# A change to a kernel

A Trainium2 kernel in raw Bass. Each change is traced through the code before it is run; then its result is given, and at the end why.

## The inputs

From the reference program:

~~~python
kernel_name = 'mk_cond_seq_d4_seqx_r4_fd4b12'
~~~

The reference program's inputs, by name, type and shape:

~~~text
x: float32 [8, 512, 256]
cond_256: float32 [8, 64]
L0_cond_attn_gamma_w: float32 [256, 64]
L0_cond_attn_beta_w: float32 [256, 64]
L0_cond_W_q: float32 [256, 256]
L0_cond_W_k: float32 [256, 256]
L0_cond_W_v: float32 [256, 256]
L0_cond_W_o: float32 [256, 256]
L0_cond_attn_alpha_w: float32 [256, 64]
L0_cond_ffn_gamma_w: float32 [256, 64]
L0_cond_ffn_beta_w: float32 [256, 64]
L0_cond_gate_w: float32 [1024, 256]
L0_cond_hidden_w: float32 [1024, 256]
L0_cond_out_w: float32 [256, 1024]
L0_cond_out_b: float32 [256]
L0_cond_ffn_alpha_w: float32 [256, 64]
L1_cond_norm_w: float32 [256, 64]
L1_cond_up_w: float32 [2048, 256]
L1_cond_down_w: float32 [256, 1024]
L2_cond_Wd: float32 [128, 256]
L2_cond_bd: float32 [128]
L2_cond_Wu: float32 [256, 128]
L2_cond_bu: float32 [256]
L2_cond_Wdd: float32 [32768, 64]
L2_cond_bdd: float32 [32768]
L2_cond_Wdu: float32 [32768, 64]
L2_cond_bdu: float32 [32768]
L3_cond_weight: float32 [256]
L3_cond_bias: float32 [256]
L3_cond_lin_w: float32 [256, 64]
L3_cond_lin_b: float32 [256]
~~~

## The kernel

This version passes the check below. Parts that the changes do not touch are left out, as marked.

~~~python
from contextlib import ExitStack
import numpy as np
import concourse.bass as bass
from concourse import mybir
F32 = mybir.dt.float32
F32R = mybir.dt.float32r
BF16 = mybir.dt.bfloat16
ALU = mybir.AluOpType
ACT = mybir.ActivationFunctionType
AX = mybir.AxisListType
P = 128
B, T, D = 8, 512, 256
HEADS, HD = 16, 16
NC = 64
FF = 1024
BN = 128
TT = T // P
KC = D // P
# ... lines 19 to 27 stand in the diff
ROUND = 1.5 * 2.0 ** 23
HYPER = 2 * BN * D // 2
SLICE = HYPER // B
HN = 256
QUARTERS = SLICE // (G * HN)
KEEP = 4
AG, AB, FG, FB, L1S = range(5)
NV = 5
# ... lines 36 to 42 left out
        self.step = 16 if dmas else 1
        self.raised = 0
    def up(self, b, key=0):
        due = (b * len(self.place) + self.place[key]) * self.per_key
        assert due <= self.raised < due + self.per_key, (self.sem, b, key, self.raised)
        self.raised += 1
        return self.sem, self.step
    def at(self, b, key=0):
        return self.sem, (b * len(self.place) + self.place[key] + 1) * self.per_key * self.step
def take(flow, n):
    for _ in range(n):
        next(flow, None)
def run(flow):
    for _ in flow:
        pass
def alternate(turns, *flows):
    for _ in range(turns):
        for flow, n in flows:
            take(flow, n)
def idle(n):
    for _ in range(n):
        yield
def fp32_terms(high, low, w_high, w_low):
    return ((high, w_high), (high, w_low), (low, w_high))
def first_batch_order(f):
# ... lines 68 to 70 left out
    run(f["qk_next"](0, 0, (2, 3)))
    f["load_weights"]()
# ... lines 73 to 82 stand in the diff
    n = b + 1
# ... lines 84 to 98 stand in the diff
    f["table"](ACT.Silu)
    take(qk0, 1)
    take(attn, 1)
# ... lines 102 to 119 left out
    ffn = f["swiglu"](b)
    take(nb, 2)
# ... lines 122 to 128 stand in the diff
    take(ffn, 2)
    take(na, 1)
    run(ffn)
# ... lines 132 to 139 left out
    l1 = f["geglu"](b)
# ... lines 141 to 147 stand in the diff
    take(l1, 2)
    run(lead)
    run(l1)
def last_order(f):
    f["change"]()
    flows = [f["l2l3"](n) for n in range(B)]
    for turn in range(B + 4):
        for n, flow in enumerate(flows):
            if turn >= n:
                next(flow, None)
def cond_seq(nc, x, cond_t, vec_t, row_t, wqk_t, wv_t, wo_t, wg_t, wh_t, wout_t, out_b, wup_t, wdown_t,
             hyper, wd_t, bdd_t, wu_t, bdu_t, bd, bu, lin_b, ln_w, ln_b, out):
# ... lines 160 to 166 stand in the diff
        def sb(name, shape, dt=F32, on=ctx):
            return on.enter_context(nc.sbuf_tensor(name, shape, dt))
# ... lines 169 to 190 stand in the diff
        XN = H[:, :].rearrange("p (t d) -> p t d", t=TT)
# ... lines 192 to 201 stand in the diff
        quant = sb("quant", [P, 2, 6], F32, big)
        HW = sb("HW", [P, G * HN], F32, big)
        HO = sb("HO", [P, HN], F32, big)
# ... lines 205 to 216 left out
        WDN = sb("WDN", [P, FC, D], BF16, big)
        with ExitStack() as s:
            PR = sb("PR", [P, 2, G, T], F32, s)
# ... lines 220 to 227 stand in the diff
            HV = sb("HV", [P, 2, FF], F32, s)
            Q16 = sb("Q16", [P, 2, FF], BF16, s)
            QT16 = sb("QT16", [P, 2, FC, P], BF16, s)
        sb("hold_first", [P, 2 * G * T], F32, big)
        with ExitStack() as s:
            OA = sb("OA", [P, 2, T], F32, s)
            ON = sb("ON", [P, TT, D], F32, s)
            OTh = sb("OTh", [P, KC, T], F32R, s)
            OTl = sb("OTl", [P, KC, T], F32R, s)
        with ExitStack() as s:
            TAB = sb("TAB", [P, (NV + 3) * D], F32, s)
            DW = sb("DW", [P, FC * D], F32, s)
        with ExitStack() as s:
            SG = sb("SG", [P, 2, T], F32, s)
            PP = sb("PP", [P, 2, T], F32, s)
# ... lines 243 to 263 left out
        rows = X1[0:B, :, :].rearrange("p t d -> p (t d)")
# ... lines 265 to 271 left out
        def signal(name, keys=(0,), dmas=0):
            return Signal(nc, ctx, name, keys, dmas)
        def pairs(a, b):
# ... lines 275 to 281 stand in the diff
        weight_loaded = [signal(f"weight_loaded_{w[0]}", dmas=1) for w in WEIGHTS]
        down_loaded = signal("weight_loaded_down", dmas=1)
        l2_loaded = signal("weights_loaded_l2", dmas=7)
# ... lines 285 to 293 left out
        down_summed = signal("down_summed")
# ... lines 295 to 309 left out
        whole_made["A"] = signal("whole_made_A", range(2))
        low_made = {k: signal(f"low_made_{k}", range(2)) for k in KINDS}
# ... lines 312 to 335 stand in the diff
        oa_turned = signal("oa_turned", range(NG))
        rec_made = signal("rec_made", range(NG))
        on_made = signal("on_made", range(NG))
        ot_turned = signal("ot_turned", range(KC))
        ot_high = signal("ot_high", range(KC))
        ot_low = signal("ot_low", range(KC))
# ... lines 342 to 392 left out
        y_scaled = signal("y_scaled")
# ... lines 394 to 407 stand in the diff
                    mm = pe.matmul(psum[:, 0, v * B:(v + 1) * B], TAB[0:NC, v * P:(v + 1) * P], cond2[0:NC, :],
                                   start=True, stop=True)
                mm.then_inc(*vecs_summed.up(0, "vecs"))
                for k in range(2):
                    n = min(512, 3 * D - 512 * k)
                    mm = pe.matmul(psum[0:B, 6 + k, 0:n], cond2[0:NC, :], TAB[0:NC, NV * D + 512 * k:NV * D + 512 * k + n],
                                   start=True, stop=True)
                mm.then_inc(*vecs_summed.up(0, "rows"))
                free[0] = vecs_made.at(0, "copied")
                free[6] = free[7] = rows_made.at(0, "sums")
                pe.wait_ge(*const_made.at(0, "va"))
# ... lines 419 to 421 left out
            def turned(b, kind, th, banks):
                yield
# ... lines 424 to 433 stand in the diff
                else:
                    free[banks[0]] = whole_made[kind].at(b, (th, 0))
                    free[banks[1]] = high_made[kind].at(b, (th, 1))
                yield
# ... lines 438 to 444 stand in the diff
                    next(halves_[0])
# ... lines 446 to 449 left out
            def qk_next(n, half, banks):
                for wq in range(2):
                    bk = banks[wq]
                    cols = slice((wq * KC + half) * P, (wq * KC + half + 1) * P)
                    if wq == 0 and half == 0:
                        pe.wait_ge(*low_made["A"].at(n, 1))
                    bank(bk)
                    k = 0
                    for kc in range(KC):
                        for w, h in ((WQKh, Hh), (WQKh, Hl), (WQKl, Hh)):
# ... lines 460 to 466 stand in the diff
                yield
            def v_next(n, banks):
                for th in range(2):
                    bank(banks[th])
                    for t2 in range(2):
                        t = 2 * th + t2
                        k = 0
                        for kc in range(KC):
                            for h, w in fp32_terms(Hh, Hl, WVh, WVl):
                                mm = pe.matmul(psum[:, banks[th], t2 * D:(t2 + 1) * D], h[:, kc, t * P:(t + 1) * P],
                                               w[:, kc, :], start=k == 0, stop=k == 5)
                                k += 1
                    mm.then_inc(*v_summed.up(n, th))
# ... lines 480 to 544 stand in the diff
                    for t in range(TT):
# ... lines 546 to 567 stand in the diff
                group_turned(NG - 1, 6)
                yield
            def attn_out(b):
# ... lines 571 to 581 stand in the diff
                    bk = 4 + th
                    bank(bk)
# ... lines 584 to 700 left out
            def hyper_slice(b):
                for q in range(QUARTERS):
# ... lines 703 to 705 left out
                    for j in range(G):
                        mm = pe.matmul(psum[32 * j:32 * j + 32, bk, 0:HN], hyper_lhs[:, :], HW[:, j * HN:(j + 1) * HN],
                                       start=True, stop=True, tile_position=(0, 32 * j))
                    mm.then_inc(*hyper_summed.up(b, q))
                    free[bk] = ho_made.at(b, q)
                    yield
# ... lines 712 to 718 stand in the diff
# ... lines 719 to 769 left out
        def scalar(act):
# ... lines 771 to 780 left out
            def norm(b, kind, th):
# ... lines 782 to 789 left out
                for c in range(KC):
# ... lines 791 to 796 left out
                    act.activation(high[:, c, tokens], psum[:, 2 * th + c, 0:2 * P], ACT.Identity, scale=g,
                                   bias=bias).then_inc(*high_made[kind].up(b, (th, c)))
                yield
                yield
            def qk_next(n, half, banks):
                yield
                yield
                for wq in range(2):
                    if half or n:
# ... lines 806 to 813 stand in the diff
                yield
                yield
                if n == 0:
                    act.wait_ge(*const_made.at(0, "va"))
                else:
                    act.wait_ge(*mixed.at(n - 1, HEADS - 1))
                for th in range(2):
                    act.wait_ge(*v_summed.at(n, th))
                    act.activation(VA[:, 2 * th:2 * th + 2, :, 0:HD],
                                   psum[:, banks[th], :].rearrange("p (t h d) -> p t h d", t=2, h=HEADS),
                                   ACT.Copy).then_inc(*v_made.up(n, th))
            def make_rows():
                act.wait_ge(*rows_made.at(0, "sums"))
                act.activation(rows[:, 3 * D:4 * D], rows[:, 3 * D:4 * D], ACT.Tanh).then_inc(*rows_tanh.up(0))
            def rows_made_(b, g, k):
# ... lines 829 to 872 stand in the diff
# ... lines 873 to 973 left out
        def vector(dve):
            def split_low(high, low, whole, key):
                dve.wait_ge(*weight_high.at(0, key))
# ... lines 977 to 983 stand in the diff
# ... lines 984 to 989 left out
                dve.tensor_scalar(scale, scale, 1.0, None, ALU.add, ALU.bypass).then_inc(*vecs_made.up(0, "done"))
# ... lines 991 to 997 left out
            def norm(b, kind, th):
# ... lines 999 to 1023 left out
                whole = XN[:, 2 * th:2 * th + 2, :].rearrange("p t d -> p (t d)").rearrange("p (c n) -> p c n", c=KC)
# ... lines 1025 to 1031 stand in the diff
                    if th == 0 and b:
# ... lines 1033 to 1036 left out
                    scaled(whole[:, 0, :], 0).then_inc(*whole_made[kind].up(b, th))
# ... lines 1038 to 1058 left out
            def qk_next(n, half, banks):
# ... lines 1060 to 1077 stand in the diff
                dve.wait_ge(*rowv_loaded.at(0))
                dve.tensor_copy(rows[:, 0:2 * D], psum[0:B, 6, 0:2 * D])
# ... lines 1080 to 1085 left out
                dve.wait_ge(*rows_made.at(0, "a"))
# ... lines 1087 to 1135 stand in the diff
                    dve.reciprocal(rec[:, :, :], o[:, :, :, HD]).then_inc(*rec_made.up(b, g))
                    dst = ON[:, :, g * G * HD:(g + 1) * G * HD].rearrange("p t (j d) -> p t j d", j=G)
# ... lines 1138 to 1155 stand in the diff
                group_norm(NG - 1, 6)
                yield
# ... lines 1158 to 1164 stand in the diff
                for th in range(2):
                    al = bc[:, R_ALPHA_A:R_ALPHA_A + 1, :].broadcast_to([P, 2, D])
                    dst = ON[:, 2 * th:2 * th + 2, :]
# ... lines 1168 to 1171 left out
                    dve.tensor_tensor(dst, psum[:, 4 + th, :].rearrange("p (t d) -> p t d", t=2), al,
                                      ALU.mult).then_inc(*ao_scaled.up(b, th))
# ... lines 1174 to 1336 left out
        def gpsimd(pool):
            def constants():
                pool.memset(ident[:, :], 0.0).then_inc(*const_made.up(0, "ident0"))
                pool.wait_ge(*const_made.at(0, "ident0"))
                pool.affine_select(out=ident[:, :], in_=ident[:, :], compare_op=ALU.not_equal, fill=1.0, base=0,
# ... lines 1342 to 1348 stand in the diff
                pool.memset(rounds[:, 1:2], -ROUND)
                pool.memset(hyper_lhs[:, :], 0.0).then_inc(*const_made.up(0, "rest"))
                for t in range(TT):
                    ins = pool.memset(VA[:, t, :, HD:2 * HD], 1.0)
                ins.then_inc(*const_made.up(0, "va"))
                pool.wait_ge(*const_made.at(0, "va"))
# ... lines 1355 to 1375 left out
            def load_weights():
# ... lines 1377 to 1382 left out
                for dst, src in ((wbase[:, 0, :].rearrange("p (c n) -> p c n", c=KC), wd_t.rearrange("(c p) n -> p c n", p=P)),
# ... lines 1384 to 1387 left out
                    pool.dma_start(dst, src).then_inc(*l2_loaded.up(0))
            def split_weight(n):
                if n not in BY_DVE:
# ... lines 1391 to 1396 stand in the diff
                pool.tensor_tensor(X1[:, :, :], X1[:, :, :], bc[:, R_ALPHA_F_B:R_ALPHA_F_B + 1, :].broadcast_to([P, TT, D]),
# ... lines 1398 to 1402 left out
            def l2l3(n):
# ... lines 1404 to 1421 left out
# ... lines 1422 to 1429 stand in the diff
            first_batch_order(f)
# ... lines 1431 to 1433 left out
        def sync(sp):
            def constants():
# ... lines 1436 to 1438 left out
                sp.dma_start(TAB[0:NC, NV * D:(NV + 3) * D], row_t).then_inc(*table_loaded.up(0))
# ... lines 1440 to 1445 stand in the diff
                yield
                yield
                for wq in range(2):
                    if wq == 1:
                        yield
                    sp.wait_ge(*qt_low.at(n, (half, wq)))
# ... lines 1452 to 1465 stand in the diff
            def make_rows():
                sp.wait_ge(*rows_made.at(0, "done"))
                sp.dma_start(rows_dram, rows).then_inc(*rows_stored.up(0))
# ... lines 1469 to 1483 stand in the diff
                yield
# ... lines 1485 to 1491 left out
            def loads(b):
# ... lines 1493 to 1495 left out
                if b + 1 < B:
                    sp.wait_ge(*xn_made["A"].at(b, 1))
# ... lines 1498 to 1503 left out
# ... lines 1504 to 1511 stand in the diff
# ... lines 1512 to 1633 left out
~~~

## The check

Each version is built for the chip and then run in the instruction-level simulator with its race detector on. The run must end, and the outputs must be finite and agree with the reference within bounds. A version can fail by a data race, a semaphore race, a deadlock, NaN or inf, wrong values, a read of memory that it has not written, or a refusal by the build. The simulator fills memory that was never written with NaN and refuses most reads of bytes that still belong to an earlier tile.

## Change 1, to the kernel above

~~~diff
--- before.py
+++ after.py
@@ -19,9 +19,14 @@
 FC = FF // P
 G = 4
 NG = HEADS // G
-STACKED = ((0, 0, 1, 1, 0, 2), (0, 1, 0, 1, 2, 0))
+STACKED = ((0, 0, 1), (0, 1, 0))
 STACK = len(STACKED[0]) * HD
+HALF = P // 2
+PAIRS = HEADS // 2
+GP = G // 2
 LEAD = 8
+UNITS = (2, 2, 1, 2, 2, 1, 2, 2, 1, 1)
+ROWS_AT = {6: 2, 11: 3}
 SOFTMAX_SCALE = 0.25
 RMS_EPS, LN_EPS = 1e-6, 1e-5
 DELTA_SCALE = 0.1
@@ -73,10 +78,10 @@
     run(f["qk_next"](0, 1, (2, 3)))
     run(f["v_next"](0, (4, 5)))
     f["rows"]()
-    lead = f["maxima_lead"](0, tuple(range(8)))
+    lead = f["maxima_lead"](0, (0, 2, 4, 6))
     for n in range(5):
         f["split_weight"](n)
-        take(lead, 8)
+        take(lead, 4)
     run(lead)
     f["quantize_down"]()
 def batch_order(f, b):
@@ -84,15 +89,14 @@
     more = n < B
     f["loads"](b)
     attn = f["attention"](b)
-    take(attn, LEAD)
+    take(attn, 10)
     nn = f["norm_next"](n) if more else idle(0)
     alternate(6, (attn, 1), (nn, 1))
     run(nn)
-    take(attn, HEADS - LEAD - 6)
-    qk0 = f["qk_next"](n, 0, (2, 3)) if more else idle(0)
+    qk0 = f["qk_next"](n, 0, (0, 1)) if more else idle(0)
     qk1 = f["qk_next"](n, 1, (6, 7)) if more else idle(0)
     nv = f["v_next"](n, (7, 6)) if more else idle(0)
-    lead = f["maxima_lead"](n, (6, 7)) if more else idle(0)
+    lead = f["maxima_lead"](n, (6,)) if more else idle(0)
     fin, hyp = f["attn_out"](b), f["hyper_slice"](b)
     take(qk0, 1)
     take(attn, 1)
@@ -122,7 +126,7 @@
     take(ffn, 1)
     f["out_bias"](b)
     take(ffn, 5)
-    alternate(4 * FC - 8, (ffn, 1), (lead, 1))
+    alternate(2 * FC - 4, (ffn, 1), (lead, 1), (ffn, 1))
     f["table"](ACT.Gelu)
     na, nb = f["norm"](b, "L", 0), f["norm"](b, "L", 1)
     take(hyp, 1)
@@ -141,7 +145,7 @@
     take(qk1, 1)
     take(l1, 2)
     run(qk1)
-    alternate(2, (l1, 2), (lead, 2))
+    alternate(2, (l1, 2), (lead, 1))
     alternate(4, (l1, 2), (lead, 1))
     take(l1, 2)
     take(hyp, 1)
@@ -160,7 +164,7 @@
     with ExitStack() as ctx:
         def dram(name, shape, dt):
             return nc.dram_tensor(name, shape, dt, kind="Internal").ap()
-        qk_dram = dram("qk_parts", (2, 3, D, T), BF16)
+        qk_dram = dram("qk_parts", (2, 2, D, T), F32)
         rows_dram = dram("rows", (B, NR * D), F32)
         hyper_dram = dram("hyper_out", (2 * B, HYPER), F32)
         mid_dram = dram("mid", (B, P, TT, D), F32)
@@ -169,22 +173,19 @@
         psum = ctx.enter_context(nc.psum_tensor("psum", [P, 8, 512], F32))
         ident = sb("ident", [P, P])
         ident16 = sb("ident16", [P, P], BF16)
-        ones = sb("ones", [P, P])
         mhalf = sb("mhalf", [P, TT])
-        zero = sb("zero", [P, 1])
-        spare = sb("spare", [P, 1])
-        rounds = sb("rounds", [P, 2])
+        columns = sb("columns", [P, 6])
+        zero, spare, rounds = columns[:, 0:1], columns[:, 1:2], columns[:, 2:4]
+        down_mean, bd_col = columns[:, 4:5], columns[:, 5:6]
         vecs = sb("vecs", [P, NV * KC, B])
         hyper_lhs = sb("hyper_lhs", [P, 32])
-        down_mean = sb("down_mean", [P, 1])
         bc = sb("bc", [P, 3, D])
         wbase = sb("wbase", [P, 2, D])
-        bd_col = sb("bd_col", [P, 1])
         bu_bc = sb("bu_bc", [P, D])
         w2_bc = sb("w2_bc", [P, D])
         big = ExitStack()
-        QS = sb("QS", [P, HEADS, T], BF16, big)
-        KS = sb("KS", [P, HEADS, T], BF16, big)
+        QS = sb("QS", [P, PAIRS, T], F32R, big)
+        KS = sb("KS", [P, PAIRS, T], F32R, big)
         Hh = sb("Hh", [P, KC, T], F32R, big)
         Hl = sb("Hl", [P, KC, T], F32R, big)
         H = sb("H", [P, KC * T], F32, big)
@@ -192,10 +193,9 @@
         XA = sb("XA", [P, TT, D], F32, big)
         X1 = sb("X1", [P, TT, D], F32, big)
         VA = sb("VA", [P, TT, HEADS, 2 * HD], F32, big)
-        MR = sb("MR", [3 * G, T], BF16, big)
+        MR = sb("MR", [2 * G, T], F32R, big)
         NM = sb("NM", [P, NG, TT, G], F32, big)
-        NMp = sb("NMp", [P, TT, 3, G], BF16, big)
-        NMr = sb("NMr", [P, TT, G], F32, big)
+        NMp = sb("NMp", [P, TT, 2, 2, GP], F32R, big)
         ss = sb("ss", [P, TT], F32, big)
         rms = sb("rms", [P, 2, TT], F32, big)
         rec = sb("rec", [P, TT, G], F32, big)
@@ -220,8 +220,7 @@
         with ExitStack() as s:
             Gh = sb("Gh", [P, KC, T], F32R, s)
             Gl = sb("Gl", [P, KC, T], F32R, s)
-            QT = sb("QT", [P, 2, 3, T], BF16, s)
-            QR = sb("QR", [P, T], F32, s)
+            QT = sb("QT", [P, 2, 2, T], F32R, s)
         with ExitStack() as s:
             ROWV = sb("ROWV", [P, 4 * D], F32, s)
         with ExitStack() as s:
@@ -275,7 +274,7 @@
             return [(i, j) for i in range(a) for j in range(b)]
         steps = range(HEADS)
         const_made = signal("const_made", ("ident0", "ident", "ident16", "rest", "va"))
-        ones_made = signal("ones_made")
+        ones_stored = signal("ones_stored", dmas=8)
         table_loaded = signal("table_loaded", dmas=4)
         rowv_loaded = signal("rowv_loaded", dmas=4)
         qkv_loaded = [signal(f"weight_loaded_{n}", dmas=1) for n in ("qk", "v")]
@@ -312,24 +311,21 @@
         halves = pairs(2, 2)
         qk_summed = signal("qk_summed", halves)
         qt_high = signal("qt_high", halves)
-        qt_rest = signal("qt_rest", halves)
-        qt_middle = signal("qt_middle", halves)
         qt_low = signal("qt_low", halves)
         qk_stored = [signal(f"qk_stored_{w}", range(2), dmas=1) for w in range(2)]
         stacks_loaded = [signal(f"stacks_loaded_{h}", dmas=12) for h in range(2)]
         v_summed = signal("v_summed", range(2))
         v_made = signal("v_made", range(2))
-        lead_summed = signal("lead_summed", pairs(LEAD, TT))
-        lead_reduced = signal("lead_reduced", pairs(LEAD, TT))
-        later = [(s, i) for s in range(HEADS - LEAD) for i in range(2)]
-        max_summed = signal("max_summed", later)
-        max_reduced = signal("max_reduced", later)
-        max_parts = signal("max_parts", pairs(NG, 4))
+        units = pairs(PAIRS, TT)
+        both_heads = [(*u, e) for u in units for e in range(2)]
+        max_summed = signal("max_summed", both_heads)
+        max_reduced = signal("max_reduced", units)
+        max_parts = signal("max_parts", pairs(NG, 2))
         max_turned = signal("max_turned", range(NG))
         max_rows = signal("max_rows", range(NG))
-        max_stored = signal("max_stored", range(NG), dmas=3)
+        max_stored = signal("max_stored", range(NG), dmas=2)
         scored = signal("scored", pairs(HEADS, G))
-        exped = signal("exped", pairs(HEADS, G))
+        exped = signal("exped", pairs(HEADS, GP))
         mixed = signal("mixed", steps)
         oa_first = signal("oa_first")
         oa_made = signal("oa_made", range(1, NG))
@@ -394,14 +390,9 @@
         y_done = signal("y_done")
         def tensor(pe):
             free = [None] * 8
-            ring_at = [0]
             def bank(k):
                 if free[k] is not None:
                     pe.wait_ge(*free[k])
-            def ring():
-                k = (4, 5, 6)[ring_at[0] % 3]
-                ring_at[0] += 1
-                return k
             def constants():
                 pe.wait_ge(*table_loaded.at(0))
                 for v in range(NV * KC):
@@ -424,10 +415,13 @@
                 yield
                 pe.wait_ge(*xn_made[kind].at(b, th))
                 for c in range(KC):
-                    bank(banks[c])
+                    if c == 0 or kind != "A":
+                        bank(banks[c])
+                    at = c * 2 * P if kind == "A" else 0
                     for t2 in range(2):
                         t = 2 * th + t2
-                        tr = pe.transpose(psum[:, banks[c], t2 * P:(t2 + 1) * P], XN[:, t, c * P:(c + 1) * P], ident[:, :])
+                        tr = pe.transpose(psum[:, banks[c], at + t2 * P:at + (t2 + 1) * P], XN[:, t, c * P:(c + 1) * P],
+                                          ident[:, :])
                 tr.then_inc(*xn_turned[kind].up(b, th))
                 if kind == "A":
                     free[banks[0]] = free[banks[1]] = whole_made["A"].at(b, th)
@@ -438,7 +432,7 @@
                 yield
                 yield
             def norm(b, kind, th):
-                return turned(b, kind, th, (2 * th, 2 * th + 1))
+                return turned(b, kind, th, (th, th) if kind == "A" else (2 * th, 2 * th + 1))
             def norm_next(n):
                 halves_ = [norm(n, "A", th) for th in range(2)]
                 for turn in range(5):
@@ -460,7 +454,7 @@
                             mm = pe.matmul(psum[:, bk, :], w[:, kc, cols], h[:, kc, :], start=k == 0, stop=k == 5)
                             k += 1
                     mm.then_inc(*qk_summed.up(n, (half, wq)))
-                    free[bk] = qt_rest.at(n, (half, wq))
+                    free[bk] = qt_low.at(n, (half, wq))
                     yield
                 yield
                 yield
@@ -480,65 +474,60 @@
                     free[banks[th]] = v_made.at(n, th)
                     yield
             def rows_turned(b, g, k):
-                into = psum[0:3 * G, k, :].bitcast(BF16)[:, 0:T]
-                pe.wait_ge(*max_parts.at(b, (g, 3)))
+                pe.wait_ge(*max_parts.at(b, (g, 1)))
                 bank(k)
                 for t in range(TT):
-                    tr = pe.transpose(into[:, t * P:(t + 1) * P], NMp[:, t, :, :].rearrange("p q j -> p (q j)"), ident16[:, :])
+                    tr = pe.transpose(psum[0:2 * G, k, t * P:(t + 1) * P],
+                                      NMp[:, t, :, :, :].rearrange("p e q j -> p (e q j)").bitcast(F32), ident[:, :])
                 tr.then_inc(*max_turned.up(b, g))
                 free[k] = max_rows.at(b, g)
+            def maxima(b, pair, t, k):
+                bank(k)
+                bank(k + 1)
+                for e in range(2):
+                    rows = slice(HALF * e, HALF * e + STACK)
+                    pe.matmul(psum[:, k + e, :], QS[rows, pair, t * P:(t + 1) * P], KS[rows, pair, :], start=True, stop=True,
+                              tile_position=(HALF * e, 0)).then_inc(*max_summed.up(b, (pair, t, e)))
+                free[k] = free[k + 1] = max_reduced.at(b, (pair, t))
             def maxima_lead(n, banks):
-                for h in range(LEAD):
+                for pair in range(LEAD // 2):
                     for t in range(TT):
-                        i = h * TT + t
-                        k = banks[i % len(banks)]
-                        if t == 0 and h == 0:
+                        if t == 0 and pair == 0:
                             pe.wait_ge(*stacks_loaded[0].at(n))
-                        bank(k)
-                        pe.matmul(psum[:, k, :], QS[0:STACK, h, t * P:(t + 1) * P], KS[0:STACK, h, :], start=True,
-                                  stop=True).then_inc(*lead_summed.up(n, (h, t)))
-                        free[k] = lead_reduced.at(n, (h, t))
-                        if h >= G and h % G == 1 and t == 1:
-                            rows_turned(n, h // G - 1, banks[(i + 1) % len(banks)])
-                        yield
-                yield
-                rows_turned(n, LEAD // G - 1, banks[0])
+                        k = banks[(pair * TT + t) % len(banks)]
+                        maxima(n, pair, t, k)
+                        if pair == GP and t == 2:
+                            rows_turned(n, 0, k)
+                        yield
+                yield
+                rows_turned(n, 1, banks[0])
                 yield
             def attention(b):
-                def scores(step, j):
+                def scores(step, i):
                     g, kc = divmod(step, G)
-                    h, k = G * g + j, ring()
-                    if kc == 0 and j == 0:
-                        pe.wait_ge(*stacks_loaded[h // 8].at(b))
+                    pair, k = GP * g + i, 4 + 2 * i
+                    if kc == 0 and i == 0:
+                        pe.wait_ge(*stacks_loaded[g // 2].at(b))
                         pe.wait_ge(*max_stored.at(b, g))
                     bank(k)
-                    pe.matmul(psum[:, k, :], KS[0:STACK + 3, h, kc * P:(kc + 1) * P], QS[0:STACK + 3, h, :], start=True,
-                              stop=True).then_inc(*scored.up(b, (step, j)))
-                    free[k] = exped.at(b, (step, j))
-                def maxima(step, i):
-                    h, k = step + LEAD, 2 * i
-                    if step == 0 and i == 0:
-                        pe.wait_ge(*stacks_loaded[1].at(b))
-                    for q in range(2):
-                        t = 2 * i + q
-                        bank(k + q)
-                        mm = pe.matmul(psum[:, k + q, :], QS[0:STACK, h, t * P:(t + 1) * P], KS[0:STACK, h, :],
-                                       start=True, stop=True)
-                    mm.then_inc(*max_summed.up(b, (step, i)))
-                    free[k] = free[k + 1] = max_reduced.at(b, (step, i))
+                    for e in range(2):
+                        rows = slice(HALF * e, HALF * e + STACK + 2)
+                        pe.matmul(psum[:, k + e, :], KS[rows, pair, kc * P:(kc + 1) * P], QS[rows, pair, :], start=True,
+                                  stop=True, tile_position=(HALF * e, 0)).then_inc(*scored.up(b, (step, 2 * i + e)))
+                    free[k] = free[k + 1] = exped.at(b, (step, i))
                 def products(step):
                     g, kc = divmod(step, G)
                     if step == 0:
                         pe.wait_ge(*v_made.at(b, 1))
                     if kc == 0:
-                        bank(7)
-                    pe.wait_ge(*exped.at(b, (step, G - 1)))
+                        bank(3)
+                    pe.wait_ge(*exped.at(b, (step, GP - 1)))
                     for j in range(G):
-                        mm = pe.matmul(psum[32 * j:32 * j + 32, 7, :], VA[:, kc, G * g + j, :], PR[:, kc % 2, j, :],
+                        mm = pe.matmul(psum[32 * j:32 * j + 32, 3, :], VA[:, kc, G * g + j, :], PR[:, kc % 2, j, :],
                                        start=kc == 0, stop=kc == TT - 1, tile_position=(0, 32 * j))
                     mm.then_inc(*mixed.up(b, step))
                     if kc == TT - 1:
-                        free[7] = oa_first.at(b) if g == 0 else oa_made.at(b, g)
+                        free[3] = oa_first.at(b) if g == 0 else oa_made.at(b, g)
                 def group_turned(g, k):
                     pe.wait_ge(*(oa_first.at(b) if g == 0 else oa_made.at(b, g)))
                     bank(k)
@@ -546,22 +535,24 @@
                         tr = pe.transpose(psum[:, k, t * P:(t + 1) * P], OA[:, g % 2, t * P:(t + 1) * P], ident[:, :])
                     tr.then_inc(*oa_turned.up(b, g))
                     free[k] = on_made.at(b, g)
+                later = iter(units[LEAD // 2 * TT:])
                 for step in steps:
                     g, kc = divmod(step, G)
+                    count = UNITS[step] if step < len(UNITS) else 0
+                    if step == 0:
+                        pe.wait_ge(*stacks_loaded[1].at(b))
                     scores(step, 0)
+                    if count:
+                        maxima(b, *next(later), 0)
                     scores(step, 1)
-                    if step + LEAD < HEADS:
-                        maxima(step, 0)
-                    scores(step, 2)
-                    if kc == 1 and g:
-                        group_turned(g - 1, 2 if step < LEAD + 2 else 0)
                     if step:
                         products(step - 1)
-                    scores(step, 3)
-                    if step in (4, 8):
-                        rows_turned(b, step // 4 + 1, ring())
-                    if step + LEAD < HEADS:
-                        maxima(step, 1)
+                    if kc == 1 and g:
+                        group_turned(g - 1, 2)
+                    if step in ROWS_AT:
+                        rows_turned(b, ROWS_AT[step], 2)
+                    if count > 1:
+                        maxima(b, *next(later), 0)
                     yield
                 products(HEADS - 1)
                 yield
@@ -571,11 +562,11 @@
                 for c in range(KC):
                     if c == 0:
                         pe.wait_ge(*on_made.at(b, NG - 1))
-                    bank(c)
+                    bank(2 + c)
                     for t in range(TT):
-                        tr = pe.transpose(psum[:, c, t * P:(t + 1) * P], ON[:, t, c * P:(c + 1) * P], ident[:, :])
+                        tr = pe.transpose(psum[:, 2 + c, t * P:(t + 1) * P], ON[:, t, c * P:(c + 1) * P], ident[:, :])
                     tr.then_inc(*ot_turned.up(b, c))
-                    free[c] = ot_low.at(b, c)
+                    free[2 + c] = ot_low.at(b, c)
                 yield
                 pe.wait_ge(*ot_low.at(b, KC - 1))
                 for th in range(2):
@@ -712,7 +703,7 @@
             def quantize_down():
                 bank(3)
                 pe.wait_ge(*down_made.at(0, 0))
-                pe.matmul(psum[:, 3, 0:1], ones[:, :], quant[:, 0, 0:1], start=True, stop=True).then_inc(*down_summed.up(0))
+                pe.matmul(psum[:, 3, 0:1], VA[:, 0, 0:P // HD, HD:2 * HD], quant[:, 0, 0:1], start=True, stop=True).then_inc(*down_summed.up(0))
                 free[3] = down_made.at(0, 1)
                 pe.wait_ge(*down_made.at(0, 6))
                 pe.wait_ge(*weight_low_pool.at(0, NW - 2))
@@ -806,8 +797,6 @@
                         act.wait_ge(*qk_stored[wq].at(*((n, 0) if half else (n - 1, 1))))
                     act.wait_ge(*qk_summed.at(n, (half, wq)))
                     act.activation(QT[:, wq, 0, :], psum[:, banks[wq], :], ACT.Copy).then_inc(*qt_high.up(n, (half, wq)))
-                    act.wait_ge(*qt_rest.at(n, (half, wq)))
-                    act.activation(QT[:, wq, 1, :], QR[:, :], ACT.Copy).then_inc(*qt_middle.up(n, (half, wq)))
                     yield
                 yield
             def v_next(n, banks):
@@ -829,44 +818,38 @@
                 if g or b:
                     act.wait_ge(*max_stored.at(*((b, g - 1) if g else (b - 1, NG - 1))))
                 act.wait_ge(*max_turned.at(b, g))
-                act.activation(MR[:, :], psum[0:3 * G, k, :].bitcast(BF16)[:, 0:T], ACT.Copy).then_inc(*max_rows.up(b, g))
+                act.activation(MR[:, :], psum[0:2 * G, k, :], ACT.Copy).then_inc(*max_rows.up(b, g))
             def maxima_lead(n, banks):
-                for h in range(LEAD):
+                for pair in range(LEAD // 2):
                     for t in range(TT):
-                        if h >= G and h % G == 1 and t == 1:
-                            rows_made_(n, h // G - 1, banks[(h * TT + t + 1) % len(banks)])
+                        if pair == GP and t == 2:
+                            rows_made_(n, 0, banks[(pair * TT + t) % len(banks)])
                         yield
                 yield
                 rows_made_(n, LEAD // G - 1, banks[0])
                 yield
             def attention(b):
-                ring_at = [0]
-                def ring():
-                    k = (4, 5, 6)[ring_at[0] % 3]
-                    ring_at[0] += 1
-                    return k
-                def exps(step, j):
-                    if j == 0 and step >= 2:
+                def exps(step, i):
+                    if i == 0 and step >= 2:
                         act.wait_ge(*mixed.at(b, step - 2))
-                    act.wait_ge(*scored.at(b, (step, j)))
-                    act.activation(PR[:, step % 2, j, :], psum[:, ring(), :], ACT.Exp,
-                                   scale=SOFTMAX_SCALE).then_inc(*exped.up(b, (step, j)))
+                    act.wait_ge(*scored.at(b, (step, 2 * i + 1)))
+                    act.activation(PR[:, step % 2, 2 * i:2 * i + 2, :], psum[:, 4 + 2 * i:6 + 2 * i, :], ACT.Exp,
+                                   scale=SOFTMAX_SCALE).then_inc(*exped.up(b, (step, i)))
                 for step in steps:
-                    for j in range(3):
-                        exps(step, j)
+                    exps(step, 0)
                     if step == G:
                         act.wait_ge(*mixed.at(b, G - 1))
-                        act.activation(OA[:, 0, :], psum[:, 7, :], ACT.Copy).then_inc(*oa_first.up(b))
-                    exps(step, 3)
-                    if step in (4, 8):
-                        rows_made_(b, step // 4 + 1, ring())
+                        act.activation(OA[:, 0, :], psum[:, 3, :], ACT.Copy).then_inc(*oa_first.up(b))
+                    exps(step, 1)
+                    if step in ROWS_AT:
+                        rows_made_(b, ROWS_AT[step], 2)
                     yield
                 yield
                 yield
             def attn_out(b):
                 for c in range(KC):
                     act.wait_ge(*ot_turned.at(b, c))
-                    act.activation(OTh[:, c, :], psum[:, c, :], ACT.Copy).then_inc(*ot_high.up(b, c))
+                    act.activation(OTh[:, c, :], psum[:, 2 + c, :], ACT.Copy).then_inc(*ot_high.up(b, c))
                 yield
                 yield
                 yield
@@ -977,7 +960,6 @@
                 dve.tensor_tensor(flat(low), flat(whole), flat(high).bitcast(F32),
                                   ALU.subtract).then_inc(*weight_low.up(0, key))
             def constants():
-                dve.memset(KS[STACK:STACK + 3, :, :], 1.0).then_inc(*ones_made.up(0))
                 dve.wait_ge(*const_made.at(0, "va"))
                 dve.wait_ge(*table_loaded.at(0))
                 dve.tensor_copy(hyper_lhs[0:NC, 0:B], cond2[0:NC, :])
@@ -1025,7 +1007,8 @@
                 def scaled(dst, c):
                     g = vecs[:, gamma * KC + c, b:b + 1]
                     bias = None if beta is None else vecs[:, beta * KC + c, b:b + 1]
-                    return dve.tensor_scalar(dst, psum[:, 2 * th + c, 0:2 * P], g, bias, ALU.mult,
+                    src = psum[:, th, 2 * P * c:2 * P * (c + 1)] if kind == "A" else psum[:, 2 * th + c, 0:2 * P]
+                    return dve.tensor_scalar(dst, src, g, bias, ALU.mult,
                                              ALU.bypass if beta is None else ALU.add)
                 dve.wait_ge(*xn_turned[kind].at(b, th))
                 if kind == "A":
@@ -1060,18 +1043,10 @@
                 yield
                 yield
                 for wq in range(2):
-                    if n or half or wq:
-                        dve.wait_ge(*qt_low.at(*((n, (half, wq - 1)) if wq else (n, (0, 1)) if half else (n - 1, (1, 1)))))
                     dve.wait_ge(*qt_high.at(n, (half, wq)))
-                    dve.tensor_tensor(QR[:, :], psum[:, banks[wq], :], QT[:, wq, 0, :],
-                                      ALU.subtract).then_inc(*qt_rest.up(n, (half, wq)))
-                    if wq == 1:
-                        yield
-                    dve.wait_ge(*qt_middle.at(n, (half, wq)))
-                    dve.tensor_tensor(QT[:, wq, 2, :], QR[:, :], QT[:, wq, 1, :],
+                    dve.tensor_tensor(QT[:, wq, 1, :], psum[:, banks[wq], :], QT[:, wq, 0, :].bitcast(F32),
                                       ALU.subtract).then_inc(*qt_low.up(n, (half, wq)))
-                    if wq == 0:
-                        yield
+                    yield
                 yield
             def make_rows():
                 dve.wait_ge(*vecs_summed.at(0, "rows"))
@@ -1087,49 +1062,26 @@
                 dve.tensor_tensor(r3, r3, rowv[:, D:2 * D], ALU.mult).then_inc(*rows_made.up(0, "b"))
                 dve.wait_ge(*rows_made.at(0, "b"))
                 dve.tensor_tensor(r3, r3, rowv[:, 2 * D:3 * D], ALU.add).then_inc(*rows_made.up(0, "done"))
-            def parts(b, g):
-                whole = NM[:, g, :, :]
-                dve.wait_ge(*(lead_reduced.at(b, (G * g + 3, 3)) if g < 2 else max_reduced.at(b, (G * g - LEAD + 3, 1))))
-                if g or b:
-                    dve.wait_ge(*max_turned.at(*((b, g - 1) if g else (b - 1, NG - 1))))
-                dve.tensor_copy(NMp[:, :, 0, :], whole).then_inc(*max_parts.up(b, (g, 0)))
-                yield
-                dve.wait_ge(*max_parts.at(b, (g, 0)))
-                dve.tensor_tensor(NMr[:, :, :], whole, NMp[:, :, 0, :], ALU.subtract).then_inc(*max_parts.up(b, (g, 1)))
-                yield
-                dve.wait_ge(*max_parts.at(b, (g, 1)))
-                dve.tensor_copy(NMp[:, :, 1, :], NMr[:, :, :]).then_inc(*max_parts.up(b, (g, 2)))
-                yield
-                dve.wait_ge(*max_parts.at(b, (g, 2)))
-                dve.tensor_tensor(NMp[:, :, 2, :], NMr[:, :, :], NMp[:, :, 1, :],
-                                  ALU.subtract).then_inc(*max_parts.up(b, (g, 3)))
-                yield
+            def maxima(b, pair, t, k):
+                dve.wait_ge(*max_summed.at(b, (pair, t, 1)))
+                if b and pair % GP == 0 and t == 0:
+                    dve.wait_ge(*max_parts.at(b - 1, (pair // GP, 1)))
+                g, i = divmod(pair, GP)
+                dve.tensor_reduce(NM[:, g, t, 2 * i:2 * i + 2], psum[:, k:k + 2, :], AX.X, ALU.max,
+                                  negate=True).then_inc(*max_reduced.up(b, (pair, t)))
             def maxima_lead(n, banks):
-                part = idle(0)
-                for h in range(LEAD):
+                for pair in range(LEAD // 2):
                     for t in range(TT):
-                        dve.wait_ge(*lead_summed.at(n, (h, t)))
-                        dve.tensor_reduce(NM[:, h // G, t:t + 1, h % G], psum[:, banks[(h * TT + t) % len(banks)], :], AX.X,
-                                          ALU.max, negate=True).then_inc(*lead_reduced.up(n, (h, t)))
-                        if t < TT - 1 or h % G:
-                            next(part, None)
-                        yield
-                    if h % G == G - 1:
-                        part = parts(n, h // G)
-                run(part)
+                        maxima(n, pair, t, banks[(pair * TT + t) % len(banks)])
+                        yield
                 yield
                 yield
             def attention(b):
-                def maxima(step, i):
-                    h = step + LEAD
-                    dve.wait_ge(*max_summed.at(b, (step, i)))
-                    dve.tensor_reduce(NM[:, h // G, 2 * i:2 * i + 2, h % G], psum[:, 2 * i:2 * i + 2, :], AX.X, ALU.max,
-                                      negate=True).then_inc(*max_reduced.up(b, (step, i)))
                 def group_out(g):
                     dve.wait_ge(*mixed.at(b, G * g + 3))
                     if g >= 2:
                         dve.wait_ge(*oa_turned.at(b, g - 2))
-                    dve.tensor_copy(OA[:, g % 2, :], psum[:, 7, :]).then_inc(*oa_made.up(b, g))
+                    dve.tensor_copy(OA[:, g % 2, :], psum[:, 3, :]).then_inc(*oa_made.up(b, g))
                 def group_norm(g, k):
                     o = psum[:, k, :].rearrange("p (t j d) -> p t j d", t=TT, j=G)
                     dve.wait_ge(*oa_turned.at(b, g))
@@ -1138,18 +1090,18 @@
                     dve.wait_ge(*rec_made.at(b, g))
                     dve.tensor_tensor(dst, o[:, :, :, 0:HD], rec[:, :, :].unsqueeze(3).broadcast_to([P, TT, G, HD]),
                                       ALU.mult).then_inc(*on_made.up(b, g))
+                later = iter(units[LEAD // 2 * TT:])
                 for step in steps:
                     g, kc = divmod(step, G)
-                    if step + LEAD < HEADS:
-                        maxima(step, 0)
-                    if kc == 1 and g:
-                        group_norm(g - 1, 2 if step < LEAD + 2 else 0)
+                    count = UNITS[step] if step < len(UNITS) else 0
+                    if count:
+                        maxima(b, *next(later), 0)
                     if kc == 0 and g >= 2:
                         group_out(g - 1)
-                    if step + LEAD < HEADS:
-                        maxima(step, 1)
-                        if step % G == G - 1:
-                            run(parts(b, (step + LEAD) // G))
+                    if kc == 1 and g:
+                        group_norm(g - 1, 2)
+                    if count > 1:
+                        maxima(b, *next(later), 0)
                     yield
                 group_out(NG - 1)
                 yield
@@ -1158,7 +1110,7 @@
             def attn_out(b):
                 for c in range(KC):
                     dve.wait_ge(*ot_high.at(b, c))
-                    dve.tensor_tensor(OTl[:, c, :], psum[:, c, :], OTh[:, c, :].bitcast(F32),
+                    dve.tensor_tensor(OTl[:, c, :], psum[:, 2 + c, :], OTh[:, c, :].bitcast(F32),
                                       ALU.subtract).then_inc(*ot_low.up(b, c))
                 yield
                 yield
@@ -1342,7 +1294,6 @@
                                    pattern=[[-1, P]], channel_multiplier=1).then_inc(*const_made.up(0, "ident"))
                 pool.wait_ge(*const_made.at(0, "ident"))
                 pool.tensor_copy(ident16[:, :], ident[:, :]).then_inc(*const_made.up(0, "ident16"))
-                pool.memset(ones[:, :], 1.0)
                 pool.memset(mhalf[:, :], -0.5)
                 pool.memset(zero[:, :], 0.0)
                 pool.memset(rounds[:, 0:1], ROUND)
@@ -1391,6 +1342,32 @@
                     pool.wait_ge(*weight_high.at(0, n))
                     pool.tensor_tensor(flat(WEIGHTS[n][2]), flat(WEIGHTS[n][3]), flat(WEIGHTS[n][1]).bitcast(F32),
                                        ALU.subtract).then_inc(*weight_low_pool.up(0, n))
+            def parts(b, g):
+                whole = NM[:, g, :, :].rearrange("p t (j e) -> p t e j", e=2)
+                pool.wait_ge(*max_reduced.at(b, (GP * g + 1, TT - 1)))
+                if g or b:
+                    pool.wait_ge(*max_turned.at(*((b, g - 1) if g else (b - 1, NG - 1))))
+                pool.tensor_copy(NMp[:, :, :, 0, :], whole).then_inc(*max_parts.up(b, (g, 0)))
+                pool.wait_ge(*max_parts.at(b, (g, 0)))
+                pool.tensor_tensor(NMp[:, :, :, 1, :], whole, NMp[:, :, :, 0, :].bitcast(F32),
+                                   ALU.subtract).then_inc(*max_parts.up(b, (g, 1)))
+            def maxima_lead(n, banks):
+                for pair in range(LEAD // 2):
+                    yield
+                    yield
+                    yield
+                    if pair % GP:
+                        parts(n, pair // GP)
+                    yield
+                yield
+                yield
+            def attention(b):
+                for step in steps:
+                    if step + 1 in ROWS_AT:
+                        parts(b, ROWS_AT[step + 1])
+                    yield
+                yield
+                yield
             def out_bias(b):
                 pool.wait_ge(*bc_loaded.at(b))
                 pool.wait_ge(*xn_made["F"].at(b, 1))
@@ -1422,8 +1399,8 @@
                 yield
             f = dict(constants=constants, norm=norm, norm_next=norm_next, split_qkv=lambda: None,
                      qk_next=lambda n, half, banks: idle(5), load_weights=load_weights, v_next=lambda n, banks: idle(2),
-                     rows=lambda: None, maxima_lead=lambda n, banks: idle(LEAD * TT + 2), split_weight=split_weight,
-                     quantize_down=lambda: None, loads=lambda b: None, attention=lambda b: idle(HEADS + 2),
+                     rows=lambda: None, maxima_lead=maxima_lead, split_weight=split_weight,
+                     quantize_down=lambda: None, loads=lambda b: None, attention=attention,
                      attn_out=lambda b: idle(4), hyper_slice=lambda b: idle(QUARTERS),
                      swiglu=lambda b: idle(4 * FC + 1), geglu=lambda b: idle(4 * TT + 3), table=lambda func: None,
                      out_bias=out_bias, change=change, l2l3=l2l3)
@@ -1440,6 +1417,12 @@
                 sp.dma_start(XA[:, :, :], x[0].rearrange("(t p) d -> p t d", p=P)).then_inc(*xa_loaded.up(0))
                 sp.dma_start(WQK[:, :, :], wqk_t.rearrange("(c p) n -> p c n", p=P)).then_inc(*qkv_loaded[0].up(0))
                 sp.dma_start(WV[:, :, :], wv_t.rearrange("(c p) n -> p c n", p=P)).then_inc(*qkv_loaded[1].up(0))
+                sp.wait_ge(*const_made.at(0, "va"))
+                for e in range(2):
+                    at = HALF * e + STACK
+                    for j in range(0, PAIRS, 2):
+                        sp.dma_start(KS[at:at + 2, j:j + 2, :].rearrange("p j (t h d) -> p (j t) h d", t=2, d=HD).bitcast(F32),
+                                     VA[0:2, :, :, HD:2 * HD]).then_inc(*ones_stored.up(0))
                 for n, v in enumerate((lin_b, ln_w, ln_b, out_b)):
                     sp.dma_start(ROWV[0:B, n * D:(n + 1) * D], v.partition_broadcast(B)).then_inc(*rowv_loaded.up(0))
             def qk_next(n, half, banks):
@@ -1452,14 +1435,16 @@
                     if n and wq == 0:
                         sp.wait_ge(*stacks_loaded[half].at(n - 1))
                     sp.dma_start(qk_dram[wq, :, half * P:(half + 1) * P, :].rearrange("h p t -> p h t"),
-                                 QT[:, wq, :, :]).then_inc(*qk_stored[wq].up(n, half))
+                                 QT[:, wq, :, :].bitcast(F32)).then_inc(*qk_stored[wq].up(n, half))
                     sp.wait_ge(*qk_stored[wq].at(n, half))
                     if n and wq == 0 and half == 0:
                         sp.wait_ge(*mixed.at(n - 1, HEADS - 1))
                     for row, part in enumerate(STACKED[wq]):
-                        src = qk_dram[wq, part, half * P:(half + 1) * P, :].rearrange("(h r) t -> r h t", r=HD)
-                        dst = (QS, KS)[wq][row * HD:(row + 1) * HD, 8 * half:8 * half + 8, :]
-                        sp.dma_start(dst, src).then_inc(*stacks_loaded[half].up(n))
+                        src = qk_dram[wq, part, half * P:(half + 1) * P, :].rearrange("(j e r) t -> e r j t", e=2, r=HD)
+                        for e in range(2):
+                            at = HALF * e + HD * row
+                            dst = (QS, KS)[wq][at:at + HD, PAIRS // 2 * half:PAIRS // 2 * (half + 1), :]
+                            sp.dma_start(dst.bitcast(F32), src[e]).then_inc(*stacks_loaded[half].up(n))
                     if wq == 0:
                         yield
                 yield
@@ -1469,15 +1454,15 @@
                 sp.wait_ge(*rows_stored.at(0))
             def rows_stored_(b, g):
                 sp.wait_ge(*max_rows.at(b, g))
-                for part in range(3):
-                    r = STACK + part
-                    sp.dma_start(QS[r:r + 1, G * g:G * g + G, :],
-                                 MR[G * part:G * part + G, :]).then_inc(*max_stored.up(b, g))
+                for e in range(2):
+                    at = HALF * e + STACK
+                    sp.dma_start(QS[at:at + 2, GP * g:GP * g + GP, :].bitcast(F32),
+                                 MR[G * e:G * e + G, :].bitcast(F32)).then_inc(*max_stored.up(b, g))
             def maxima_lead(n, banks):
-                for h in range(LEAD):
+                for pair in range(LEAD // 2):
                     for t in range(TT):
-                        if h >= G and h % G == 1 and t == 1:
-                            rows_stored_(n, h // G - 1)
+                        if pair == GP and t == 2:
+                            rows_stored_(n, 0)
                         yield
                 yield
                 rows_stored_(n, LEAD // G - 1)
@@ -1504,8 +1489,8 @@
                 hyper_load(b, 0)
             def attention(b):
                 for step in steps:
-                    if step in (4, 8):
-                        rows_stored_(b, step // 4 + 1)
+                    if step in ROWS_AT:
+                        rows_stored_(b, ROWS_AT[step])
                     yield
                 yield
                 yield
~~~

### Trace

1. The diff, hunk by hunk.
- Constants: `STACKED` gets 3 parts (48 rows). New: `HALF`=64, `PAIRS`=8, `GP`=2, `UNITS`, `ROWS_AT`.
- Orders: lead turns and banks, `take(attn, 10)`, `qk0` on banks 0,1.
- Buffers: `qk_dram` is F32. `ones` is dropped and small columns are merged. `QS`, `KS`, `MR`, `NMp` and `QT` are F32R. `QR` and `NMr` go.
- Signals: `ones_made` becomes `ones_stored` (8 DMAs). `qt_rest`, `qt_middle` and the lead signals go. `max_summed`, `max_reduced`, `max_parts` and `exped` get new keys.
- PE: A-norm uses one bank per half, maxima and scores use row tiles 0 and 64, products use bank 3, attn_out uses banks 2,3.
- `quantize_down` reads ones from `VA`.
- ACT: two-bank exps. DVE: two-bank maxima, KS memset removed. Pool: `parts` moved here. SP: DMAs of ones, stack loads and max rows.

2. Is the new stack layout right? Q holds parts (0,0,1) and K holds (0,1,0), giving hh + hl + lh over 48 rows. `"(j e r) t -> e r j t"` splits 128 rows into 4 pairs, 2 heads and 16 rows. Each half has 2 tensors × 3 rows × 2 = 12 DMAs, which is `dmas=12`. Scores read rows 64e..64e+49. Head 2i+e lands in bank k+e and in `PR` slot 2i+e. This matches.

3. Do the max rows land properly? `NM` holds j'=2i+e, and the view `(j e) -> e j` feeds `NMp[t,e,q,j]`. The transpose gives row 4e+2q+j. The DMA sends `MR[4e:4e+4]` in order q,j to `QS[64e+48+q, GP*g+j]`. It is 2 DMAs per group, as `max_stored` says. The second part is the F32R residual. Pool touches only SBUF here and waits on `max_parts` between its two dependent instructions. The layout holds.

4. Could the later maxima starve a group? `UNITS` sums to 16 = 4 pairs × 4. Cumulative counts are 2,4,5,7,9,10,12,14,15,16. Group 2 needs unit (5,3), index 7, issued by step 4. Pool runs `parts` at step 5 and PE turns it at step 6. Group 3 needs index 15, issued at step 9, with parts at 10 and turning at 11. Both are stored before scores at 8 and 12. No wait points forward.

5. Does the lead close a cycle? Pool runs group 0's parts at turn index 7 and PE turns it at index 10 (pair 2, t 2). In batch 0 that is bank 4, which waits for `max_reduced` (2,2). ACT's group 1 copy waits for `max_stored` 0, issued by SP at the same index 10. `alternate` gives 12+2+4=18 turns, equal to 16+2, then `run(lead)`. This also closes.

6. Do product and group banks conflict? At step 4 PE issues `products(3)`, then ACT copies bank 3 as `oa_first`. At step 5 `products(4)` calls `bank(3)`, which waits for it. `group_out(1)` at step 8 waits for `mixed` 7, and `products(8)` waits for `oa_made` 1. Bank 2 alternates between group turning (5, 9, 13) and rows (6, 11), each through `free[2]`. Attn_out then waits on banks 2 and 3.

7. `scores` calls only `bank(k)` while writing k and k+1. Within attention both free entries are set together. In batch 0 the last lead users of 4,5 and 6,7 set both (i=14, i=15). For later batches the last users of bank 5 stand in left-out FFN lines, so this cannot be settled.

8. A-norm puts c=0 and c=1 in one bank at columns 0 and 256. DVE reads `psum[:, th, 2*P*c:...]`, and `free` waits for `whole_made["A"]`. QT: ACT writes high after `qk_stored`, DVE writes low after `qt_high`, and SP stores after `qt_low`. The removed waits guarded `QR`, which is gone, and the middle part in `QT`, which ACT no longer makes. DVE keeps its five turns.

9. Space: `QS` and `KS` stay at 16384 bytes each. QT+QR was 6144+2048 and QT is now 8192. `MR` grows by 1024, `ones` gives back 512, and `NMp`/`NMr` shrink slightly. Growth is about half a KiB and the total cannot be formed.

10. `quantize_down` reads `VA[:, 0, 0:8, HD:2*HD]`, 8×16=128 columns of ones. Pool wrote them before `"va"`, and PE waits for `"va"` in its constants. V copies write only columns 0:HD. That operand is sound.

11. Who writes the ones rows of `KS`, and what orders them? Previously DVE did: `dve.memset(KS[STACK:STACK + 3, :, :], 1.0)`. No removed line waits on `ones_made`. PE's score reads followed later DVE increments that it waited for. Now SP issues 2×4 DMAs after `"va"`. Their destination splits 512 as 2×16×16 over two pairs, shape [2,4,16,16], equal to `VA[0:2, :, :, HD:2*HD]`. Values and count (8) are right.

12. Does anything wait for these DMAs? `ones_stored` occurs only in its definition and in `.then_inc(*ones_stored.up(0))`. An unchanged left-out line cannot use this new name, since the old version had no such signal. `scores(0,0)` waits for `stacks_loaded[0]`, `max_stored` (0,0) and bank 4, then reads `KS[0:50, ...]`, rows 48,49 included; `e=1` reads rows 112,113.

13. Might a later SP DMA's wait cover them? `stacks_loaded` counts its own 12 DMAs and `max_stored` its own 2. The Trainium skill's DMA page states that completion is not FIFO per issuing engine, and that a dependent access needs the first DMA's completion semaphore. The ones DMA has 2 partitions outermost, so it may use few engines, while the stack loads have 16 rows. Whether their full counts establish that all earlier ones writes landed is not settled here. The DMA writes are likely unordered with the PE reads.

14. Does time save it? The ones would land long before the first scores, so values would probably be correct. That is timing, not an ordering edge. The detector could stay silent only if it credits same-queue order.

15. Forecast: a data race between the SP ones DMAs into `KS` and the first score matmuls, on every schedule. The bank 5 question of step 7 is only possible. Deadlock, values and shapes came out sound, so the race should be met first.

Verdict before the run: it fails with a data race (chance of passing: 30 in 100).

### Result

The version was refused by the build.

~~~text
AssertionError: matmul: the stationary operand (lhsT) lowers to [[2048, 128], [32, 8], [1, 16]], which must be a [K, M] pattern with exactly one free dimension (got 3 dims including the partition dim); slice or rearrange lhsT so its free dims merge (the compiler back end: "RHS AP can only have one free dimension")
  line 1570, in cond_seq: block.tensor(tensor)
  line 757, in tensor: first_batch_order(f)
  line 86, in first_batch_order: f["quantize_down"]()
  line 706, in quantize_down: pe.matmul(psum[:, 3, 0:1], VA[:, 0, 0:P // HD, HD:2 * HD], quant[:, 0, 0:1], start=True, stop=True).then_inc(*down_summed.up(0))
~~~

## Trying a fix

The build refuses the stationary operand at line 706. Its pattern is `VA[:, 0, 0:P // HD, HD:2 * HD]`: partition step 2048, then 8 heads at step 32 and 16 ones at step 1. These two free dimensions cannot merge because each head holds 32 columns. Dropping `ones` set this off; step 10 counted the 128 values but not the dimensions. The repair needs one free dimension without spending space on `ones` again. One ones column per head, over 4 t and 16 heads, is 64 values at step 32, and t's step 512 is 16 times 32. Two matmuls, on column tiles 0 and 64, fill all 128 output partitions. Step 12 also found that nothing waits on `ones_stored`; the first score now waits for its 8 DMAs.

~~~diff
--- before.py
+++ after.py
@@ -507,4 +507,6 @@
                     g, kc = divmod(step, G)
                     pair, k = GP * g + i, 4 + 2 * i
+                    if b == 0 and step == 0 and i == 0:
+                        pe.wait_ge(*ones_stored.at(0))
                     if kc == 0 and i == 0:
                         pe.wait_ge(*stacks_loaded[g // 2].at(b))
@@ -704,5 +706,8 @@
                 bank(3)
                 pe.wait_ge(*down_made.at(0, 0))
-                pe.matmul(psum[:, 3, 0:1], VA[:, 0, 0:P // HD, HD:2 * HD], quant[:, 0, 0:1], start=True, stop=True).then_inc(*down_summed.up(0))
+                for e in range(2):
+                    mm = pe.matmul(psum[HALF * e:HALF * (e + 1), 3, 0:1], VA[:, :, :, HD].rearrange("p t h -> p (t h)"),
+                                   quant[:, 0, 0:1], start=True, stop=True, tile_position=(0, HALF * e))
+                mm.then_inc(*down_summed.up(0))
                 free[3] = down_made.at(0, 1)
                 pe.wait_ge(*down_made.at(0, 6))
~~~

The operand now has 64 columns in one free dimension, and both halves sum the same 128 partitions before the single increment. The added wait asks for 128, which the 8 DMAs give after `va`, so it closes no cycle. No buffer grows. Left open are the 64-wide column tile, bank 5 taken without its own wait, and the build's view of the later F32R matmuls, none of which the first run reached. Chance of passing: 66 in 100.

The patched version failed with a data race.

~~~text
PsumBankConflict: PSUM bank conflict (core 0): DVE READ(psum) and the earlier PE WRITE(psum) both use PSUM bank 5, partitions 0-31, and nothing orders them: the earlier instruction is PE instruction #820 and engine DVE is only synchronized with PE instructions through #818. Two engines may not access one 2048-byte PSUM bank within the same 32-partition quadrant at the same time, reads included and whether or not their bytes overlap (here partitions 0-127 on PE and 0-127 on DVE): the bank is one single-ported RAM per partition and the hardware does not arbitrate. On trn2 the NEFF runs to completion and NRT reports TRAINIUM_NC_ERROR_TYPE_PSUM_COLLISION (NRT_EXEC_COMPLETED_WITH_ERR, code 1004), a colliding read can return corrupted data and a colliding Activation or DVE write is mostly dropped; measured for every pairing of a PE write, an Activation read or write and a DVE read or write in one block, clean across quadrants and across banks. Order the two with a semaphore wait, or put them on different banks. (neuron-cc's scheduler fences such pairs, in a pass concourse does not run; Til
~~~

### A second try, on top of the first

The run shows that the first fault is gone: the operand of `quantize_down` builds, and another fault shows that the refusal hid. PE instruction #820 writes bank 5 while DVE, ordered only through #818, still has a read of bank 5 to do. Step 7 left this open: `scores` writes banks `k` and `k + 1` but calls only `bank(k)`. In the change that pair is 4 and 5, or 6 and 7; the old ring waited for every bank that it took. Inside attention both entries match, but `attn_out` already gives them different signals, `ao_scaled` for th 0 and 1. The reader is likely a DVE instruction of a left-out feed-forward part, before the next batch's `scores(0, 0)`. `scores` has to wait for both banks, as `maxima` does.

~~~diff
--- before.py
+++ after.py
@@ -513,4 +513,5 @@
                         pe.wait_ge(*max_stored.at(b, g))
                     bank(k)
+                    bank(k + 1)
                     for e in range(2):
                         rows = slice(HALF * e, HALF * e + STACK + 2)
~~~

The wait takes whatever signal the last user of bank 5 or 7 recorded, so the write follows that bank's reader. Inside attention it repeats the first wait. The recorded reader belongs to work issued before these scores, so no cycle should form, and no space or count changes. The build passed, which removes most earlier doubts. Left are the identity of #820, which rests on unseen lines, and later races or wrong values that the stop hid. Chance of passing: 77 in 100.

The patched version passed the check.

The passing run confirms that the operand builds and that the missing order was on the banks `scores` takes. The patch cures both faults for the check; it was not run on a chip. It gives up one matmul for two. That `attn_out` frees bank 5 by `ao_scaled`, and that a feed-forward read collided, are guesses at left-out lines. No run tested the `ones_stored` wait or the bank 7 wait alone.

## Why change 1 failed

The rule for the first fault comes from the message: lhsT must be a [K, M] pattern with exactly one free dimension. Before the change, the whole `ones` tile met it.

The second fault, which the refusal hid, falls under the rule that two engines may not use one PSUM bank in the same 32-partition quadrant at once, reads included, as the Trainium skill's PSUM page states. Before the change, each score matmul took one bank of `ring()` and waited for it.

On a chip. The build refuses this version, so no program exists and nothing reaches a chip.

The trace in hindsight. Step 10 went wrong. It counted 128 columns, checked the writer and the `"va"` wait, and concluded "That operand is sound". The form of a stationary operand was never tested. Step 15 repeated this by calling the shapes sound, and it ranked a race as met first, although a build refusal precedes any simulator finding.

Step 7 was right to doubt `scores`: the run after the first try stopped on bank 5. Step 15 rated that question as only possible, yet one wait per bank could have been asked for from the printed lines alone, whoever the last reader was.

Steps 11 to 13 found that nothing waits on `ones_stored`. That reading stands. Whether the detector would have reported a race there was never tested, because the patched version has the wait since the first try.

To carry over. When a change makes a matmul's stationary operand a slice of a larger tile, write out its [step, count] pairs and check that the free dimensions merge into one; a correct element count and writer do not establish that. When a step comes to write two banks where it wrote one, give each bank its own wait unless every earlier user of both is known to free them together or another wait already orders the new writes after those users.
